# A change to a kernel

A Trainium2 kernel in Tile. Each change is traced through the code before it is run; then its result is given, and at the end why.

## The inputs

From the reference program:

~~~python
kernel_name = 'mk_decoder_postln_d2_seqx_r8_a44d4e'
~~~

The reference program's inputs, by name, type and shape:

~~~text
x: float32 [32, 128, 128]
ctx_1024: float32 [32, 128, 128]
mask_BxS2_bk0: bool [32, 128]
mask_Bx1xSxS2_ik1: int32 [32, 1, 128, 128]
L0_attn_Wk: float32 [128, 128]
L0_attn_Wv: float32 [128, 128]
L0_attn_Wr: float32 [128, 128]
L0_attn_Wo: float32 [128, 128]
L0_attn_spatial_decay: float32 [128]
L0_attn_spatial_first: float32 [128]
L0_attn_mix_k: float32 [128]
L0_attn_mix_v: float32 [128]
L0_attn_mix_r: float32 [128]
L0_xattn_sa_wq: float32 [128, 1024]
L0_xattn_sa_wk: float32 [128, 1024]
L0_xattn_sa_wv: float32 [128, 1024]
L0_xattn_sa_wo: float32 [1024, 128]
L0_xattn_sa_bo: float32 [128]
L0_xattn_ca_wq: float32 [128, 1024]
L0_xattn_ca_wk: float32 [128, 1024]
L0_xattn_ca_wv: float32 [128, 1024]
L0_xattn_ca_wo: float32 [1024, 128]
L0_xattn_ca_bo: float32 [128]
L0_xattn_ln1_g: float32 [128]
L0_xattn_ln1_b: float32 [128]
L0_xattn_ln2_g: float32 [128]
L0_xattn_ln2_b: float32 [128]
L0_xattn_ln3_g: float32 [128]
L0_xattn_ln3_b: float32 [128]
L0_xattn_fc1_w: float32 [128, 512]
L0_xattn_fc1_b: float32 [512]
L0_xattn_fc2_w: float32 [512, 128]
L0_xattn_fc2_b: float32 [128]
L0_ffn_norm_weight: float32 [128]
L0_ffn_gate_w: float32 [8, 128]
L0_ffn_w1: float32 [8, 256, 128]
L0_ffn_b1: float32 [8, 256]
L0_ffn_w2: float32 [8, 128, 256]
L0_ffn_b2: float32 [8, 128]
L1_attn_Wq: float32 [128, 128]
L1_attn_bq: float32 [128]
L1_attn_Wk: float32 [128, 128]
L1_attn_bk: float32 [128]
L1_attn_Wv: float32 [128, 128]
L1_attn_bv: float32 [128]
L1_attn_Wo: float32 [128, 128]
L1_attn_bo: float32 [128]
L1_xattn_Wq: float32 [128, 128]
L1_xattn_bq: float32 [128]
L1_xattn_Wk: float32 [128, 128]
L1_xattn_bk: float32 [128]
L1_xattn_Wv: float32 [128, 128]
L1_xattn_bv: float32 [128]
L1_xattn_Wo: float32 [128, 128]
L1_ffn_gate_w: float32 [8, 128]
L1_ffn_w1: float32 [8, 128, 448]
L1_ffn_w2: float32 [8, 448, 128]
L1_ffn_w3: float32 [8, 128, 448]
~~~

## The kernel

This version passes the check below. Parts that the changes do not touch are left out, as marked.

~~~python
from contextlib import ExitStack
import numpy as np
import concourse.bass as bass
import concourse.tile as tile
from concourse import mybir
from concourse.masks import make_identity
F32 = mybir.dt.float32
FR = mybir.dt.float32r
BF = mybir.dt.bfloat16
U8 = mybir.dt.uint8
I32 = mybir.dt.int32
AF = mybir.ActivationFunctionType
ALU = mybir.AluOpType
AX = mybir.AxisListType
PSUM = bass.MemoryType.PSUM
NEG = -3.4028234663852886e38
G = 4
GT = G * 128
# ... lines 19 to 29 stand in the diff
           ap="e", ok="pt", ares="cs", oT="v", xwo="pt", mi="xb", m="msk", cx="xs", cc="v", xt="pt", xr="v", xp="e",
           xres="cs", pre="big", turn="xs", turnw="v", kT="xs", kh="x", kl="cs", hot="xs", d="big", w="e", hh="e", hl="qk",
           w2="pt", eo="big", kres="v", mx0="xs", mx1="cs", s0="msk", s1="xb", x="x")
BANKS = dict(mm=3, S=2, PT=2, PV=1)
BANK = dict(xT="PT", rproj="mm", rout="mm", vproj="PT", q="mm", k="mm", scores="S", pT="PT", pv="PV",
            oproj="mm", fc1="mm", fc2="S", logits="mm", logitsT="PT", cT="PT", hid="mm", outp="S", b2="PT", bank="PV",
            v9="mm", rope="mm", cross0="mm", cross1="S", mrow="PT", norm="PT", oT="S", aout="PT", one="mm", silu0="mm",
            silu1="S", xout="PT", turn="PT", turnw="PT", count="PT", disp0="S", disp1="mm", h1="mm", h3="S", h13="mm", eo="PT",
            eo0="PT", comb="mm")
L5 = dict(load=-2, pre=0, route=0, hid=4, outp=5, turn=5, post=6, done=7)
L6 = dict(pre=0, rope=2, v=3, part=5, spill=12, take=16, smax=19, mrow=19, mread=4, probs=29, values=30,
          norm=32, oproj=34, done=38)
L7 = dict(pre=1, one=2, v=3, part=4, spill=9, mask=13, take=13, probs=14, values=16, oproj=18, ln=22, done=24)
# ... lines 43 to 49 stand in the diff
    def __getitem__(self, k):
        return self.get()[k]
class Net:
    def __init__(self, ctx, tc, a, ngroups):
        self.ctx, self.tc, self.nc, self.a, self.ng = ctx, tc, tc.nc, a, ngroups
        nc = self.nc
        self.cst = ctx.enter_context(tc.tile_pool(name="cst", bufs=1))
        self.wp = ctx.enter_context(tc.tile_pool(name="wp", bufs=1))
        self.ps = ctx.enter_context(tc.tile_pool(name="ps", bufs=1, space=PSUM))
# ... lines 59 to 64 stand in the diff
        make_identity(nc, self.ident)
        self.identb = self.cst.tile([128, 128], BF, name="identb")
        nc.gpsimd.tensor_copy(self.identb, self.ident)
        self.mhalf = self.cst.tile([128, G], F32, name="mhalf")
        nc.gpsimd.memset(self.mhalf, -0.5)
        self.rev = self.cst.tile([128, 8], F32, name="rev")
        nc.gpsimd.iota(self.rev, [[-1, 8]], base=8, channel_multiplier=0,
                       allow_small_or_imprecise_dtypes=True)
    def pst(self, use):
        tag = BANK[use]
        return self.ps.tile([128, 512], F32, name=tag, tag=tag, bufs=BANKS[tag])
    def t(self, use, shape=None, dt=F32, p=128):
        tag = TAG[use]
        return self.wk.tile([p] + (shape or [GT]), dt, name=tag, tag=tag, bufs=BUFS[tag])
    def tok(self, tag):
        return self.t(tag, [G, 128])
    def row(self, key, n=128, pool=None):
        t = (pool or self.cst).tile([128, n], F32, name="row_" + key)
        self.nc.sync.dma_start(out=t, in_=self.a[key].partition_broadcast(128))
        return t
    def col(self, key, n=1, pool=None):
        t = (pool or self.cst).tile([128, n], F32, name="col_" + key)
        self.nc.sync.dma_start(out=t, in_=self.a[key])
        return t
    def w8(self, dt=F32):
        return self.wp.tile([128, 2064], dt, name="w8", tag="w8", bufs=W8)
    def load(self, dst, key, lo=0):
        n = dst.shape[-1]
        self.nc.sync.dma_start(out=dst, in_=self.a[key][:, lo:lo + n])
        return dst
    def halves(self, st, hi, lo):
        self.nc.scalar.copy(hi, st)
        self.nc.gpsimd.tensor_tensor(lo, st, hi.bitcast(F32), ALU.subtract)
    def split_slab(self, key, lo=0, n=1024, t=None):
        if t is None:
            t = self.w8(FR)
        hi, lw = t[:, 0:n], t[:, n:2 * n]
        for c in range(0, n, 512):
            m = min(512, n - c)
            st = self.wp.tile([128, 512], F32, name="wst", tag="wst", bufs=1)[:, :m]
            self.nc.sync.dma_start(out=st, in_=self.a[key][:, lo + c:lo + c + m])
            self.halves(st, hi[:, c:c + m], lw[:, c:c + m])
        return hi, lw
    def split(self, src, tag):
        nc = self.nc
        hi, lo = self.t(tag, dt=FR), self.t(tag, dt=FR)
        nc.scalar.copy(hi, src)
        nc.vector.tensor_tensor(lo, src, hi.bitcast(F32), ALU.subtract)
        return hi, lo
    def mm3(self, out, wh, wl, xh, xl):
        mm = self.nc.tensor.matmul
# ... lines 116 to 136 stand in the diff
        return x
    def putx(self, g, x, final=False, queue=None):
        if final:
            d = self.a["out"][g * G:(g + 1) * G].rearrange("b s d -> s b d")
        else:
            self.stage[g] += 1
            d = self.src[g] = self.dp.tile([128, G, 128], F32, name=f"x{self.stage[g]}_{g}")
        (queue or self.nc.sync).dma_start(out=d, in_=x)
    def xT_ps(self, x):
        t = self.pst("xT")
        for b in range(G):
            self.nc.tensor.transpose(t[:, b * 128:(b + 1) * 128], x[:, b, :], self.ident)
        return t
    def ln(self, r, eps, gb=None, act=False):
        nc = self.nc
        R = range(r.shape[1])
        st = self.sm.tile([128, G, 6], F32, name="bst")
        mv = self.sm.tile([128, G, 2], F32, name="bmv")[:, 0:len(R)]
        for b in R:
            nc.vector.bn_stats(st[:, b, :], r[:, b, :])
        for b in R:
            nc.vector.bn_aggr(mv[:, b, :], st[:, b, :])
        rs = self.rsq(mv[:, :, 1], eps)
        if act:
            nm = self.sm.tile([128, G], F32, name="bnm")
            nc.gpsimd.tensor_tensor(nm, mv[:, :, 0], rs, ALU.mult)
            nc.gpsimd.tensor_scalar(nm, nm, -1.0, 0.0, ALU.mult, ALU.add)
        def apply(x=None):
            if x is None:
                x = self.tok("y")
            for b in R:
                if act:
                    nc.scalar.activation(x[:, b, :], r[:, b, :], AF.Identity, bias=nm[:, b:b + 1], scale=rs[:, b:b + 1])
                elif gb is None:
# ... lines 171 to 185 left out
    def rwkv_setup(self):
# ... lines 187 to 189 left out
        t = self.w8()
# ... lines 191 to 202 left out
    def rwkv_parts(self, g, done, cuts=1):
        nc, a = self.nc, self.a
        st = {}
# ... lines 206 to 208 left out
        C = [slice(c * n, c * n + n) for c in range(cuts)]
        fl = lambda t: t.rearrange("p b s -> p (b s)")
        def some(*names):
            t = self.w8()
            for i, m in enumerate(names):
                st[m] = r3(t[:, i * 516:i * 516 + (516 if m in ("zb", "za", "sb", "sa") else GT)])
        def load(c):
            src = a["xT"].rearrange("d (b s) -> d b s", s=128)[:, g * G:(g + 1) * G, :]
            if c.start == 0:
                some("xT", "xx", "er", "v")
            xT, xx = st["xT"][:, c], st["xx"][:, c]
            nc.gpsimd.memset(xx[0:32, :, 0:1], 0.0)
            nc.gpsimd.memset(xx[32:64, :, 127:128], 0.0)
            nc.sync.dma_start(out=xT, in_=src[:, c])
# ... lines 223 to 225 left out
        def mix(c):
            if c.start == 0:
                some("m0", "m1", "m2", "eku")
            xT, xx = st["xT"][:, c], st["xx"][:, c]
            eng.tensor_tensor(xx, xx, xT, ALU.subtract)
            for i in range(3):
                nc.vector.scalar_tensor_tensor(st[f"m{i}"][:, c], xx, self.rone[:, i:i + 1], xT, ALU.mult, ALU.add)
        def proj(c):
            if c.start == 0:
                some("zb", "za", "sb", "sa")
            zb = st["zb"][:, c]
            nc.gpsimd.memset(zb[:, :, 0:1], 0.0)
            nc.gpsimd.memset(st["za"][:, c, 0:1], 0.0)
            for i in range(3):
                p = r3(self.pst("rproj"))[:, c]
                nc.tensor.matmul(out=p, lhsT=self.rw[:, i * 128:(i + 1) * 128], rhs=st[f"m{i}"][:, c],
                                 start=True, stop=True)
                if i == 0:
                    nc.scalar.activation(zb[:, :, 1:129], p, AF.Exp)
                    nc.scalar.activation(st["eku"][:, c], p, AF.Exp, bias=self.ru)
                elif i == 1:
                    nc.scalar.copy(st["v"][:, c], p)
                else:
                    nc.scalar.activation(st["er"][:, c], p, AF.Exp, scale=-1.0)
# ... lines 250 to 264 left out
        def out(c):
            if c.start == 0:
                st["r"] = self.tok("rres")
            o = self.pst("rout").rearrange("p (b d) -> p b d", d=128)
# ... lines 269 to 282 left out
        parts = (load, mix, proj, scan, ratio, out, post)
        return [(i + 0.5 * k, lambda f=f, c=c: f(c)) for i, f in enumerate(parts) for k, c in enumerate(C)]
    def xattn_w(self, n, i):
        w = {"gb": (self.row(f"ln{i}_g"), self.row(f"ln{i}_b"))}
        ks = ("wq", "wk", "wv")
        if self.spare is None:
            for k in ks:
                w[k] = self.split_slab(f"{n}_{k}")
        else:
            t = {k: self.w8(FR) for k in ks}
            for c in range(0, 1024, 512):
                for k in ks:
                    x = self.load(self.t("wstage"), f"{n}_{k}", c)
# ... lines 296 to 298 left out
        if self.spare is None:
            t = self.w8()
# ... lines 301 to 305 left out
    def xattn_units(self, g, getw, kv, done):
        nc = self.nc
        w = Later(getw)
        st = {}
        def load():
            st["x"] = self.hand.pop(g) if g in self.hand else self.getx(g)
            if kv:
# ... lines 313 to 315 left out
        def pre():
            st["xh"], st["xl"] = self.split(self.xT_ps(st.pop("x")), "sx")
            st["kh"], st["kl"] = self.split(st.pop("c"), "sc") if kv else (st["xh"], st["xl"])
            msk = self.t("mask0")
            nc.gpsimd.tensor_scalar(msk, st.pop("mu"), NEG, 0.0, ALU.mult, ALU.add)
            st["msk"] = msk
            st["v"] = {}
        def vproj(half, b):
            f = slice(half * 512, half * 512 + 512)
            t = slice(b * 128, (b + 1) * 128)
            vp = self.pst("vproj")
            self.mm3(vp, st["kh"][:, t], st["kl"][:, t], w["wv"][0][:, f], w["wv"][1][:, f])
            v = self.t("v")
            (nc.scalar.copy if b % 2 else nc.vector.tensor_copy)(v, vp)
            st["v"][half, b] = v
        def proj(p):
            f = slice(p * 128, (p + 1) * 128)
            qp = self.pst("q")
            self.mm3(qp, w["wq"][0][:, f], w["wq"][1][:, f], st["xh"], st["xl"])
            qk = self.t("qk", [2, GT])
            qt, kt = qk[:, 0, :], qk[:, 1, :]
            nc.scalar.copy(qt, qp)
            kp = self.pst("k")
            self.mm3(kp, w["wk"][0][:, f], w["wk"][1][:, f], st["kh"], st["kl"])
            nc.vector.tensor_copy(kt, kp)
            st["q", p] = qt, kt
        def scores(p):
# ... lines 343 to 355 stand in the diff
                mx = self.sm.tile([128, G], F32, name="mx")
                nm = self.sm.tile([128, G], F32, name="nm")
                su = self.sm.tile([128, G], F32, name="su")
                ri = self.sm.tile([128, G], F32, name="ri")
                for b in range(G):
                    t = slice(b * 128, (b + 1) * 128)
                    self.seen = nc.vector.tensor_tensor_reduce(e[:, t], s[h][:, t], msk[:, t], 1.0, NEG, ALU.add,
                                                               ALU.max, mx[:, b:b + 1])
                nc.gpsimd.tensor_scalar(nm, mx, -0.125, 0.0, ALU.mult, ALU.add)
                for b in range(G):
                    t = slice(b * 128, (b + 1) * 128)
                    nc.scalar.activation(e[:, t], e[:, t], AF.Exp, bias=nm[:, b:b + 1], scale=0.125,
# ... lines 368 to 399 stand in the diff
            if p % 2 == 0:
# ... lines 401 to 406 stand in the diff
            x = st.pop("x")
            st["xb"] = self.tok("sxb")
            nc.gpsimd.tensor_tensor(st["xb"], x, w["bo"].unsqueeze(1).to_broadcast([128, G, 128]), ALU.add)
        def oproj():
            o = self.pst("oproj").rearrange("p (b d) -> p b d", d=128)
            for b in range(G):
                for p in range(8):
                    nc.tensor.matmul(out=o[:, b, :], lhsT=st["ot", p // 4][:, p % 4, b * 128:(b + 1) * 128],
                                     rhs=w["wo"][:, p * 128:(p + 1) * 128], start=p == 0, stop=p == 7)
            res = self.tok("sres")
            nc.vector.tensor_tensor(res, o, st["xb"], ALU.add)
# ... lines 418 to 425 stand in the diff
                    u.append((LAG["v0"] + b // 2, lambda b=b: vproj(0, b)))
            if p < 4:
                u.append((LAG["v1"], lambda b=p: vproj(1, b)))
            if p == 5:
                u += [(LAG["pv"], again), (LAG["pv"] + 1, bias)]
            if p == 7:
                u += [(LAG["oproj"], oproj), (LAG["oproj"] + 1, lambda: done(st["ln"]()))]
            units.append(u)
        return units
    def ctx_load(self, g):
        t = self.t("ctx")
        self.nc.sync.dma_start(out=t, in_=self.a["ctxT"][:, g * GT:(g + 1) * GT])
        return t
    def fc_w(self):
        w = {"gb": (self.row("ln3_g"), self.row("ln3_b"))}
        self.wx = self.w8(FR)
        w["f1"] = self.split_slab("fc1_w", 0, 512, self.wx)
        w["f2"] = self.load(self.w8()[:, 0:512] if self.spare2 is None else self.spare2, "fc2_w")
        w["b1"] = self.col("fc1_b", 4)
        w["b2"] = self.row("fc2_b")
        return w
    def fc_parts(self, g, getw, done):
        nc = self.nc
        w = Later(getw)
        st = {}
        def load():
            st["x"] = self.getx(g)
        def pre():
            x = st["x"]
            st["xh"], st["xl"] = self.split(self.xT_ps(x), "fx")
            xb = self.tok("fxb")
            nc.gpsimd.tensor_tensor(xb, x, w["b2"].unsqueeze(1).to_broadcast([128, G, 128]), ALU.add)
            st["xb"] = xb
        def fc1(f):
            c = slice(f * 128, (f + 1) * 128)
            hp = self.pst("fc1")
# ... lines 462 to 465 left out
        def fc2():
            o = self.pst("fc2").rearrange("p (b d) -> p b d", d=128)
# ... lines 468 to 471 left out
            res = self.tok("fres")
            nc.vector.tensor_tensor(res, o, st["xb"], ALU.add)
            st["ln"] = self.ln(res, 1e-5, w["gb"])
            st["x1"] = self.tok("x1")
            nc.sync.dma_start(out=st["x1"], in_=self.x1[g])
        def post():
            res = self.tok("fres2")
            nc.vector.tensor_tensor(res, st["ln"](), st["x1"], ALU.add)
            st["ln"] = self.ln(res, 1e-5)
        return [load, pre] + [lambda f=f: (fc1(f), fc1(f + 1)) for f in (0, 2)] + [fc2, post,
                                                                                         lambda: done(st["ln"]())]
    def top2(self, v):
        nc, sm = self.nc, self.sm
        n = v.shape[1]
        e8 = [128, n, 8]
        rev = self.rev.unsqueeze(1).to_broadcast(e8)
        oh, mx = [], []
        for i in range(2):
# ... lines 490 to 492 left out
            nc.vector.tensor_tensor(eq, v, m.unsqueeze(2).to_broadcast(e8), ALU.is_equal)
# ... lines 494 to 497 left out
            nc.vector.tensor_tensor(o, eq, c.unsqueeze(2).to_broadcast(e8), ALU.is_equal)
            oh.append(o)
            mx.append(m)
# ... lines 501 to 505 left out
    def logits(self, gw, xh, xl, lg):
        nc = self.nc
        lp = self.pst("logits")
        self.mm3(lp[0:8, :], gw[0], gw[1], xh, xl)
        lt = self.t("lt", p=8)
        nc.scalar.copy(lt, lp[0:8, :])
        tp = self.pst("logitsT")
        for b in range(G):
            nc.tensor.transpose(tp[:, b * 8:b * 8 + 8], lt[:, b * 128:(b + 1) * 128], self.ident[0:8, 0:8])
        nc.vector.tensor_copy(lg, tp[:, 0:G * 8].rearrange("p (b e) -> p b e", e=8))
    def gate_w(self, key):
        nc = self.nc
        t = self.col(key, 8)
        hi = self.cst.tile([128, 8], FR, name=key + "h")
        lo = self.cst.tile([128, 8], FR, name=key + "l")
# ... lines 521 to 533 left out
    def moe_units(self, g, getw, done):
        nc, sm = self.nc, self.sm
        w = Later(getw)
        st = {}
        def load():
            st["x"] = self.getx(g)
        def pre():
            x = st.pop("x")
# ... lines 542 to 552 left out
            th = self.t("mx1" if g % 2 else "mx0", dt=FR)
            tl = self.t("mx1" if g % 2 else "mx0", dt=FR)
# ... lines 555 to 560 left out
        def route():
# ... lines 562 to 572 left out
            nc.vector.tensor_tensor(c, o1, p[:, 0, :].unsqueeze(2).to_broadcast([128, G, 8]), ALU.mult)
            nc.vector.tensor_tensor(o2, o2, p[:, 1, :].unsqueeze(2).to_broadcast([128, G, 8]), ALU.mult)
            nc.vector.tensor_tensor(c, c, o2, ALU.add)
            st["c"] = c
        def turn_c():
            c = st["c"]
            tp = self.pst("cT")
            for b in range(G):
                nc.tensor.transpose(tp[0:8, b * 128:(b + 1) * 128], c[:, b, :], self.ident)
            ct = self.t("ct8", p=8)
            nc.scalar.copy(ct, tp[0:8, :])
            st["ct"] = ct
        def hid(e):
            hs = []
            for i in range(2):
                k = e * 2 + i
                hi, lo = w["w1"][k // 8]
                f = slice(k % 8 * 128, k % 8 * 128 + 128)
                hp = self.pst("hid")
# ... lines 592 to 594 left out
                hs.append(h)
            st["h", e] = hs
        def outp(e):
            hs = st.pop(("h", e))
            o = self.pst("outp").rearrange("p (b d) -> p b d", d=128)
# ... lines 600 to 608 left out
        def post():
            o = self.pst("b2").rearrange("p (b d) -> p b d", d=128)
# ... lines 611 to 613 left out
            res = self.tok("mres")
            nc.vector.tensor_tensor(res, o, st["acc"], ALU.add)
            st["ln"] = self.ln(res, 1e-5)
        units = []
        for e in range(8):
            u = [(L5["hid"], lambda e=e: hid(e)), (L5["outp"], lambda e=e: outp(e))]
            if e == 0:
                u = [(L5["load"], load), (L5["pre"], pre), (L5["route"], route), (L5["turn"], turn_c)] + u
            if e == 7:
                u += [(L5["post"], post), (L5["done"], lambda: done(st["ln"]()))]
            units.append(u)
# ... lines 625 to 632 left out
    def scratch(self, k):
        if self.dst is None:
            self.dst = []
            for i in range(3):
                d = self.dp.tile([64, 2, 8, 2, GT], BF, name=f"d_st{i}")
                self.nc.sync.dma_start(out=d[48:64], in_=self.a["pad_bf"])
                self.dst.append(d)
# ... lines 640 to 651 left out
    def stack(self, d, h, slab=False):
        if slab:
            s = self.wp.tile([128, 4128], BF, name="w8", tag="w8", bufs=W8)
# ... lines 655 to 660 left out
    def pad9(self):
        self.v9 = []
        t = self.w8()
        self.more9(t[:, 768:2064])
        return t[:, 0:768]
    def more9(self, t):
        for k in range(min(t.shape[1] // VT, V9 * G - len(self.v9))):
# ... lines 668 to 671 left out
            self.v9.append((v, c))
    def values9(self, j, v, ps, ob, last):
# ... lines 674 to 676 left out
        calls = []
        for par in range(2):
            c = (pq * 2 + par) * 128
            for k in range(4):
                h = 2 * (pq * 4 + k) + par
                calls.append((o[k * 32:k * 32 + WV, c:c + 128], v[:, h * 9:h * 9 + WV], ps[par][:, k * 128:(k + 1) * 128],
                              dict(start=True, stop=True, tile_position=(0, k * 32))))
        self.block(calls, last)
        ob = ob or self.t("ob")
        nc.scalar.copy(ob[:, pq * 256:pq * 256 + 256], o[:, pq * 256:pq * 256 + 256])
        return ob
    def bank(self):
        if self.pvz is None:
            self.pvz = self.pst("bank")
            self.nc.vector.memset(self.pvz, 0.0)
        return self.pvz
    def v9proj(self, g, b, kh, kl, wh, wl, bv):
        vp = self.pst("v9")
        t = slice(b * 128, (b + 1) * 128)
        self.mm3(vp[:, 0:128], kh[:, t], kl[:, t], wh, wl)
        k = (g + 1) % V9 * G + b
        if k >= len(self.v9):
            self.more9(self.w8())
# ... lines 700 to 713 left out
    def att_units(self, g, getw, done):
        nc, sm = self.nc, self.sm
        w = Later(getw)
        st = {}
        b3 = lambda t: t.rearrange("p (b s) -> p b s", s=128)
        bc = lambda t: t.unsqueeze(1).to_broadcast([128, G, 128])
        def load():
            st["x"] = self.getx(g)
        def pre():
            st["xh"], st["xl"] = self.split(self.xT_ps(st.pop("x")), "ax")
        def rope(i, half):
            n = 2 * i + 1 - half
            f = slice(n * 128, n * 128 + 128)
            qp = self.pst("rope")
# ... lines 728 to 731 left out
            if half:
                nc.gpsimd.tensor_tensor(t, t, st.pop(("t", i)), ALU.add)
            st["t", i] = t
        def part(i):
            if i == 0:
                st["p"] = self.parts()
            self.parts3(st.pop(("t", i)), [st["p"][:, a, i, :] for a in range(3)], self.t("ar"), i == 1)
        def spill():
            st["d"] = self.spill(g, st.pop("p"))
        def take(h):
            st["s", h] = self.stack(st["d"], h, g > 1 and h == 0)
        def vproj(b):
            st["v", b] = self.v9proj(g, b, st["xh"], st["xl"], w["w"][0][:, 512:640], w["w"][1][:, 512:640], w["bv"])
        def cross(j, l):
            b, pq = j // 2, j % 2
            t = slice(b % 2 * 128, b % 2 * 128 + 128)
            sk = st["s", b // 2]
            s = [self.pst("cross1" if l else "cross0") for _ in range(2)]
            calls = []
            for k in range(4):
                for par in range(2):
                    p = slice(par * 64, par * 64 + 64)
                    calls.append((s[par][:, k * 128:(k + 1) * 128], sk[p, pq * 4 + k, l, t],
                                  sk[p, pq * 4 + k, 1 - l, t], dict(start=True, stop=True)))
            self.block(calls)
# ... lines 757 to 765 left out
        def mrow(h):
            tp = self.pst("mrow")
            nc.tensor.transpose(tp[0:32, 0:128], st["mx"][:, h].rearrange("p a q b -> p (a q b)"), self.ident)
# ... lines 769 to 772 left out
        def mwrite(h):
            d = self.dp.tile([2, 32, 128], BF, name="d_m", tag="d_m", bufs=4)
            nc.sync.dma_start(out=d.rearrange("a r i -> r a i"), in_=st.pop(("m", h)))
            st["m", h] = d
        def mread(h):
            d = st.pop(("m", h))
# ... lines 779 to 781 left out
        def probs(j):
            s = cross(j, 1)
            st["p", j] = []
            for par in range(2):
                p = self.t("ap")
                st["last", j] = nc.scalar.activation(p, s[par], AF.Exp, scale=8 ** -0.5)
                st["p", j].append(p)
        def values(j):
            st["ob", j // 2] = self.values9(j, st["v", j // 2], st.pop(("p", j)), st.get(("ob", j // 2)),
                                              st.pop(("last", j)))
        def norm(b):
            ob = st.pop(("ob", b))
            tp = self.pst("norm")
            for s in range(4):
                nc.tensor.transpose(tp[:, s * 128:(s + 1) * 128], ob[:, s * 128:(s + 1) * 128], self.ident)
# ... lines 797 to 801 left out
            nc.vector.tensor_tensor(st["ok"][:, b], tv[:, :, 0:8], r.unsqueeze(2).to_broadcast([128, 16, 8]), ALU.mult)
        def again():
            st["x"] = self.getx(g)
        def bias():
            st["res"] = self.tok("ares")
            nc.gpsimd.tensor_tensor(st["res"], st.pop("x"), bc(w["bo"]), ALU.add)
        def oproj():
            tp = self.pst("oT")
            for b in range(G):
                nc.tensor.transpose(tp[:, b * 128:(b + 1) * 128], st["ok"][:, b].rearrange("p h d -> p (h d)"),
                                    self.ident)
            oT = self.t("oT")
            nc.scalar.copy(oT, tp)
            o = self.pst("aout").rearrange("p (b d) -> p b d", d=128)
# ... lines 816 to 818 left out
            res = st.pop("res")
            nc.vector.tensor_tensor(res, o, res, ALU.add)
            st["ln"] = self.ln(res, 1e-5, act=True)
        units = []
        for j in range(8):
            h, odd = j // 4, j % 2
            u = [(L6["smax"], lambda j=j: smax(j)), (L6["probs"], lambda j=j: probs(j), 2),
                 (L6["values"], lambda j=j: values(j), 1)]
            if j == 0:
                u += [(0, load), (L6["pre"], pre), (L6["spill"], spill)]
                u += [(L6["v"] + 2 * b, lambda b=b: vproj(b)) for b in range(G)]
# ... lines 830 to 832 left out
            if j % 4 == 0:
                u.append((L6["take"], lambda h=h: take(h)))
# ... lines 835 to 837 left out
            if odd:
                u.append((L6["norm"], lambda b=j // 2: norm(b)))
            if j == 5:
                u += [(L6["norm"] - 2, again), (L6["norm"], bias)]
            if j == 7:
                o = L6["oproj"]
                u += [(o, oproj), (L6["done"], lambda: done(st["ln"](), nc.scalar))]
            units.append([p if len(p) > 2 else (*p, -p[0]) for p in u])
        return units
    def xat_w(self):
        w = {}
        if not hasattr(self, "wx"):
            self.wx = self.w8(FR)
# ... lines 851 to 857 left out
    def xat_units(self, g, getw, done):
        nc = self.nc
        w = Later(getw)
        st = {}
# ... lines 862 to 868 left out
        def mask():
            st["m"] = self.t("m", [G, 128], BF)
            nc.vector.tensor_scalar(st["m"], st.pop("mi"), 0.0, -1e9, ALU.is_equal, ALU.mult)
        def pre():
            st["xh"], st["xl"] = self.split(self.xT_ps(st.pop("x")), "cx")
            st["kh"], st["kl"] = self.split(st.pop("c"), "cc")
        def one(i, xh, xl):
            f = slice(i * 128, i * 128 + 128)
            qp = self.pst("one")
# ... lines 878 to 881 left out
        def part(i):
            if i == 0:
                st["p"] = self.parts()
            self.parts3(st.pop(("t", i)), [st["p"][:, a, i, :] for a in range(3)], self.t("xr"), i == 1)
        def spill():
            st["d"] = self.spill(g + self.ng, st.pop("p"))
        def take(h):
            st["s", h] = self.stack(st["d"], h)
        def vproj(b):
            st["v", b] = self.v9proj(g + self.ng, b, st["kh"], st["kl"], w["w"][0][:, 256:384], w["w"][1][:, 256:384],
                                     w["bv"])
        def probs(j):
            b, pq = j // 2, j % 2
            t = slice(b % 2 * 128, b % 2 * 128 + 128)
            s = [self.pst("silu1" if j % 2 else "silu0") for _ in range(2)]
            for par in range(2):
                nc.tensor.matmul(out=s[par], lhsT=self.identb,
                                 rhs=st["m"][:, b, :].unsqueeze(1).to_broadcast([128, 4, 128]), start=True, stop=False)
            calls = []
            for k in range(4):
                for par in range(2):
                    r = slice(par * 64, par * 64 + 64)
                    calls.append((s[par][:, k * 128:(k + 1) * 128], st["s", b // 2][r, pq * 4 + k, 1, t],
                                  st["s", b // 2][r, pq * 4 + k, 0, t], dict(start=False, stop=k == 3)))
            self.block(calls)
            ps = []
            for par in range(2):
                p = self.t("xp")
                nc.scalar.activation(p, s[par], AF.Tanh, scale=0.5 * 8 ** -0.5)
                st["last", j] = nc.vector.scalar_tensor_tensor(p, p, 1.0, s[par], ALU.add, ALU.mult)
                ps.append(p)
            st["p", j] = ps
        def values(j):
            st["ob", j // 2] = self.values9(j, st["v", j // 2], st.pop(("p", j)), st.get(("ob", j // 2)),
                                              st.pop(("last", j)))
        def oproj(b):
            ob = st.pop(("ob", b))
            if b == 0:
                st["op"] = self.pst("xout").rearrange("p (b d) -> p b d", d=128)
# ... lines 921 to 925 left out
            if b == G - 1:
                res = self.tok("xres")
                nc.vector.tensor_tensor(res, st["op"], st["x"], ALU.add)
                st["ln"] = self.ln(res, 1e-5)
        units = []
        for j in range(8):
            u = [(L7["probs"], lambda j=j: probs(j), 2), (L7["values"], lambda j=j: values(j), 1)]
            if j == 0:
                u += [(0, load), (L7["pre"], pre), (L7["spill"], spill), (L7["mask"] - 2, mload), (L7["mask"], mask)]
                u += [(L7["v"] + b, lambda b=b: vproj(b)) for b in range(G)]
# ... lines 936 to 938 left out
            if j % 4 == 0:
                u.append((L7["take"], lambda h=j // 4: take(h)))
            if j % 2:
                u.append((L7["oproj"], lambda b=j // 2: oproj(b)))
            if j == 7:
                u += [(L7["ln"], lambda: st.update(y=st["ln"]())), (L7["done"], lambda: done(st["y"]))]
            units.append([p if len(p) > 2 else (*p, -p[0]) for p in u])
        return units
    def cap_w(self):
# ... lines 948 to 954 left out
        w["slot"] = self.cst.tile([128, 8, CAP], F32, name="slot")
        nc.gpsimd.iota(w["slot"], [[0, 8], [1, CAP]], base=1, channel_multiplier=0,
# ... lines 957 to 959 left out
    def presplit(self, key, i, d):
        nc = self.nc
        t = self.t("pre", [2, 1024], FR)
        for c in range(0, 1024, 512):
            st = self.wp.tile([128, 512], F32, name="wst", tag="wst", bufs=1)
# ... lines 965 to 967 left out
    def cap_w13(self, w, i):
        t = self.w8(FR)[:, 0:2048].rearrange("p (z c) -> p z c", z=2)
        self.nc.sync.dma_start(out=t.bitcast(F32), in_=w["d13"][i])
        w["w13"].append((t[:, 0, :], t[:, 1, :]))
    def turn(self, c, use):
        nc = self.nc
        tp = self.pst(use)
        for k in range(3):
            n = min(3, 8 - 3 * k) * CAP
            nc.tensor.transpose(tp[0:n, k * 128:k * 128 + 128], c[:, k * 3 * CAP:k * 3 * CAP + n], self.ident)
        t = self.t(use, [384])
        nc.scalar.copy(t[0:3 * CAP, 0:256], tp[0:3 * CAP, 0:256])
        nc.vector.tensor_copy(t[0:2 * CAP, 256:384], tp[0:2 * CAP, 256:384])
        return t
    def cap_sg(self, sg, getw, done):
        nc, sm = self.nc, self.sm
        w = Later(getw)
        st = {}
        NB = 2 * G
        e8 = lambda t: t.unsqueeze(2).to_broadcast([128, NB, 8])
        def load(i):
            st["x", i] = self.getx(2 * sg + i)
        def pre(i):
            x = st.pop(("x", i))
            st["T", i] = self.split(self.xT_ps(x), "kT")
            xf = x.rearrange("p b d -> p (b d)")
            xh = self.t("kh", dt=FR)
            xl = self.t("kl", dt=FR)
            nc.scalar.copy(xh, xf)
            nc.gpsimd.tensor_tensor(xl, xf, xh.bitcast(F32), ALU.subtract)
            st["k", i] = xh, xl
        def logit(i):
            if i == 0:
                st["lg"] = sm.tile([128, NB, 8], F32, name="r_lg", bufs=1)
            self.logits(w["g"], *st.pop(("T", i)), st["lg"][:, i * G:(i + 1) * G, :])
        def route():
            lg = st.pop("lg")
            mx = sm.tile([128, NB], F32, name="r_mx", bufs=1)
            nc.vector.reduce_max(mx, lg, AX.X)
            nc.vector.tensor_tensor(lg, lg, e8(mx), ALU.subtract)
            nc.scalar.activation(lg, lg, AF.Exp)
            s = sm.tile([128, NB], F32, name="r_s", bufs=1)
            nc.vector.reduce_sum(s, lg, AX.X)
            nc.vector.reciprocal(s, s)
            nc.vector.tensor_tensor(lg, lg, e8(s), ALU.mult)
            (o1, o2), _ = self.top2(lg)
            m = sm.tile([128, NB, 8], F32, name="r_m", bufs=1)
            mb = sm.tile([128, NB, 8], BF, name="r_mb", bufs=1)
            nc.vector.tensor_tensor(m, o1, o2, ALU.add)
            nc.vector.tensor_copy(mb, m)
            cp = self.pst("count")
            nc.tensor.matmul(out=cp[:, 0:NB * 8], lhsT=w["tri"], rhs=mb.rearrange("p b e -> p (b e)"),
                             start=True, stop=True)
            cnt = cp[:, 0:NB * 8].rearrange("p (b e) -> p b e", e=8)
            kept = sm.tile([128, NB, 8], F32, name="r_k", bufs=1)
            nc.vector.scalar_tensor_tensor(kept, cnt, float(CAP), m, ALU.is_le, ALU.mult)
            pos = sm.tile([128, NB, 8], F32, name="r_pos", bufs=2)
            nc.vector.tensor_tensor(pos, cnt, kept, ALU.mult)
            pr = sm.tile([128, NB, 8], F32, name="r_pr", bufs=2)
            nc.vector.tensor_tensor(pr, lg, kept, ALU.mult)
            st["pos"], st["pr"] = pos, pr
        def onehot(bb):
            d = self.t("hot", [8, CAP], FR)
            nc.vector.tensor_tensor(d, w["slot"], st["pos"][:, bb, :].unsqueeze(2).to_broadcast([128, 8, CAP]),
                                    ALU.is_equal)
            return d
# ... lines 1034 to 1041 stand in the diff
                nc.tensor.matmul(out=p, lhsT=part[:, b * 128:(b + 1) * 128], rhs=d, start=True, stop=True)
                for lo, n in ((0, 4), (4, 4)) if z else ((0, 6), (6, 2)):
                    k = z * 8 + lo
                    (nc.vector.tensor_copy if z else nc.scalar.copy)(
                        st["d"][k // 6][:, k % 6:k % 6 + n, bb, :],
                        p[:, lo * CAP:(lo + n) * CAP].rearrange("p (e c) -> p e c", c=CAP))
        def weigh(bb):
            c = self.t("w", [8, CAP])
            nc.vector.tensor_tensor(c, onehot(bb).bitcast(F32),
                                    st["pr"][:, bb, :].unsqueeze(2).to_broadcast([128, 8, CAP]), ALU.mult)
            st["ct", bb] = self.turn(c.rearrange("p e c -> p (e c)"), "turnw")
        def w13(k):
            hi, lo = w["w13"][k // 8]
            f = slice(k % 8 * 128, k % 8 * 128 + 128)
            return hi[:, f], lo[:, f]
        N = NB * CAP
        def hid(e, fs):
            xh, xl = (st["d"][k // 6][:, k % 6].rearrange("p b c -> p (b c)") for k in (e, 8 + e))
            for f in fs:
                n = 128 if f < 3 else 64
                p1 = self.pst("h1" if f < 3 else "h13")
                self.mm3(p1[:, 0:N], *w13(e * 7 + f), xh, xl)
                if f < 3:
                    p3 = self.pst("h3")
                    self.mm3(p3[:, 0:N], *w13(e * 7 + 4 + f), xh, xl)
                    h3 = p3[:, 0:N]
# ... lines 1068 to 1072 left out
                hh = self.t("hh", [N], FR)
                if f == 0:
                    st["hl", e] = self.t("hl", [4, N], FR)
                hl = st["hl", e][:, f, :]
                nc.scalar.copy(hh, s)
                nc.gpsimd.tensor_tensor(hl, s, hh.bitcast(F32), ALU.subtract)
                st.setdefault(("h", e), []).append((hh, hl))
        def w2load(e):
            st["w2", e] = [self.t("w2", dt=FR) for z in range(2)]
            for z in range(2):
                nc.sync.dma_start(out=st["w2", e][z].bitcast(F32), in_=w["w2"][e // 2, :, z, e % 2 * 512:e % 2 * 512 + 512])
        def outp(e):
            if e == 0:
                st["eo"] = [self.t("eo", [G, 8, CAP]) for q in range(2)]
            w2 = st.pop(("w2", e))
            o = self.pst("eo" if sg else "eo0")
            hs = st.pop(("h", e))
            prods = []
            for f, (hh, hl) in enumerate(hs):
                wh, wl = (t[:, f * 128:f * 128 + 128] for t in w2)
                prods += [(wh, hh), (wl, hh)]
                if f:
                    prods.append((w2[0][:, f * 128 - 128:f * 128], hs[f - 1][1]))
            prods.append((w2[0][:, f * 128:f * 128 + 128], hl))
            for n, (a_, b_) in enumerate(prods):
                nc.tensor.matmul(out=o[:, 0:N], lhsT=a_, rhs=b_, start=n == 0, stop=n == len(prods) - 1)
            ov = o[:, 0:N].rearrange("p (q b c) -> p q b c", q=2, c=CAP)
            for q in range(2):
                nc.vector.tensor_copy(st["eo"][q][:, :, e, :], ov[:, q])
        def combine(bb):
            i, b = bb // G, bb % G
            if b == 0:
                st["res", i] = self.tok("kres")
            es = self.turn(st["eo"][i][:, b].rearrange("p e c -> p (e c)"), "turn")
            ct = st.pop(("ct", bb))
            o = self.pst("comb")
            for k in range(3):
                n = min(3 * CAP, 8 * CAP - k * 3 * CAP)
                nc.tensor.matmul(out=o[:, 0:128], lhsT=ct[0:n, k * 128:k * 128 + 128],
                                 rhs=es[0:n, k * 128:k * 128 + 128], start=k == 0, stop=k == 2)
            nc.vector.tensor_tensor(st["res", i][:, b, :], o[:, 0:128], st["x", i][:, b, :], ALU.add)
            if b == G - 1:
                st["ln", i] = self.ln(st.pop(("res", i)), 1e-5)
        def post(i):
            done(2 * sg + i, st.pop(("ln", i))())
        return dict(load=load, pre=pre, logit=logit, route=route, dispatch=dispatch, weigh=weigh, hid=hid, w2load=w2load,
                    outp=outp, combine=combine, post=post)
    def cap_units(self, nsg, getw, done):
        D = L8["start"]
        P = [dict(self.cap_sg(sg, getw, done), first=sg == 0) for sg in range(nsg)]
        units = [[] for _ in range(9 * nsg + 1)]
# ... lines 1124 to 1139 left out
        def expert(p, e):
# ... lines 1141 to 1145 left out
            for b in (((2 * e - 8, 2 * e - 7) if e > 3 else ()) if p["first"] else (e,)):
                p["weigh"](b)
        for sg in range(nsg + 1):
            u = units[9 * sg]
            u.append((D, lambda sg=sg: mixed(sg)))
            if sg < nsg:
                p = P[sg]
                for i in range(2):
                    u += [(i, lambda p=p, i=i: p["load"](i)), (i + L8["pre"], lambda p=p, i=i: p["pre"](i)),
                          (i + L8["logit"], lambda p=p, i=i: p["logit"](i)),
                          (D + i + L8["load"], lambda p=p, i=i: p["load"](i))]
                u.append((L8["route"], p["route"]))
                u += [(D + 1 + e, lambda p=p, e=e: expert(p, e)) for e in range(8)]
        return units
def pipeline(items):
    for _, _, f in sorted(items, key=lambda z: (round(z[0], 3), z[1])):
        f()
def build(tc, a, ngroups=8, first=0, last=8):
    with ExitStack() as ctx:
# ... lines 1165 to 1167 left out
        on = lambda k: first <= k < last
        put = lambda k, g: lambda x, queue=None: n.putx(g, x, k == last - 1, queue)
# ... lines 1170 to 1172 left out
        n.x1 = [a["x0tok"][:, g * G:(g + 1) * G, :] for g in R] if first else [None] * ngroups
# ... lines 1174 to 1179 left out
        def place(us, at, step=1):
            for i, u in enumerate(us):
                for lag, f, *rank in u:
                    items.append((at + (i + lag) * step, rank[0] if rank else lag, f))
        def ahead(at, f):
            if at < 0:
                f()
            else:
                items.append((at, 0, f))
        N = 8 * ngroups
        first_unit = {}
        at = 0
# ... lines 1192 to 1210 left out
        if on(3):
            u = first_unit[3]
            FCS = [FC[k] for k in ("load", "pre", "fc1", "fc1", "fc2", "post", "done")]
# ... lines 1214 to 1217 left out
        if on(4):
            u = first_unit[4]
            ahead(u - AHEAD[4], lambda: load(4))
            ahead(u + 2, lambda: w[4].update(w2=n.load(n.w8()[:, 0:2048], "moe_w2")))
# ... lines 1222 to 1243 left out
def prep(i):
# ... lines 1245 to 1247 left out
    d = {
        "xtok": c(i["x"].transpose(1, 0, 2)),
        "xT": c(i["x"].transpose(2, 0, 1).reshape(128, 4096)),
# ... lines 1251 to 1256 left out
    for n in ("sa", "ca"):
        for k in ("wq", "wk", "wv"):
            d[f"{n}_{k}"] = c(i[f"L0_xattn_{n}_{k}"])
# ... lines 1260 to 1322 left out
~~~

## The check

Each version is built for the chip and then run in the instruction-level simulator with its race detector on. The run must end, and the outputs must be finite and agree with the reference within bounds. A version can fail by a data race, a semaphore race, a deadlock, NaN or inf, wrong values, a read of memory that it has not written, or a refusal by the build. The simulator fills memory that was never written with NaN and refuses most reads of bytes that still belong to an earlier tile. Tile gives a tile its slot at its first write; tiles of one tag take their slots in the order in which the code first writes them, while other ready work may be reordered; a deadlock over slots is found when the kernel is built.

## Change 1, to the kernel above

~~~diff
--- before.py
+++ after.py
@@ -19,11 +19,11 @@
 SHIFT = {1: 0, 2: 0, 3: 4, 4: 0, 5: -24, 6: 8, 7: 0}
 CUTS = 2
 CAP = 40
-W8 = 8
+W8 = 7
 V9 = 5
 WV = 24
 VT = 15 * 9 + WV
-BUFS = dict(big=4, v=8, qk=3, e=6, pt=4, xs=4, cs=5, xb=2, msk=2, res=2, x=4)
+BUFS = dict(big=5, v=8, qk=3, e=6, pt=4, xs=4, cs=5, xb=2, msk=2, res=2, x=4)
 TAG = dict(y="x", rres="res", wstage="xs", sx="xs", sc="cs", mask0="msk", v="v", qk="qk", e="e", p="pt",
            o="big", sxb="xb", sres="res", ctx="res", fx="xs", fxb="v", fh="big", fres="res", x1="x", fres2="res", lt="res",
            mt="res", acc="xb", ct8="msk", mh="v", mres="res", parts="qk", stack="big", ob="v", ax="cs", at="pt", ar="pt",
@@ -43,7 +43,8 @@
 L8 = dict(pre=3, logit=4, route=8, load=7, start=11)
 FC = dict(load=-11, pre=-10, fc1=-8, fc2=-7, post=-6, done=-5)
 AHEAD = {2: 8, 3: 32, 4: 24, 5: 20, 6: 40, 7: 164}
-LAG = dict(pre=1, proj=2, v0=1, v1=6, scores=3, values=5, pv=6, oproj=7)
+DRAIN = 3
+LAG = dict(pre=1, proj=2, v0=1, v1=6, scores=3, pv=6, oproj=7)
 class Later:
     def __init__(self, get):
         self.get = get
@@ -59,6 +60,7 @@
         self.sm = ctx.enter_context(tc.tile_pool(name="sm", bufs=3))
         self.dp = ctx.enter_context(tc.tile_pool(name="dp", bufs=1, space=bass.MemoryType.DRAM))
         self.hand = {}
+        self.toturn, self.topv = [], []
         self.last = self.seen = self.pvz = self.dst = self.spare = self.spare2 = None
         self.wk = ctx.enter_context(tc.tile_pool(name="wk", bufs=1))
         self.ident = self.cst.tile([128, 128], F32, name="ident")
@@ -116,21 +118,50 @@
         mm(out=out, lhsT=wh, rhs=xh, start=True, stop=False)
         mm(out=out, lhsT=wh, rhs=xl, start=False, stop=False)
         mm(out=out, lhsT=wl, rhs=xh, start=False, stop=True)
-    def block(self, calls, waits=None):
-        mm, tc = self.nc.tensor.matmul, self.tc
+    def block(self, calls, *waits):
+        tc = self.tc
+        def mm(out, lhsT, rhs, more):
+            if more is None:
+                return self.nc.tensor.transpose(out, lhsT, rhs)
+            return self.nc.tensor.matmul(out=out, lhsT=lhsT, rhs=rhs, **more)
         dep = lambda i, of, kind: tc.add_manual_dep(
             i, of.name, mybir.DependencyInfo(kind, mybir.DependencyReason.DATA), reason="block")
         for n, (out, w, x, more) in enumerate(calls):
             if n == 0:
-                i = mm(out=out, lhsT=w, rhs=x, **more)
-                if waits is not None:
-                    dep(i.ins, waits.ins, mybir.DependencyClass.Sync)
+                i = mm(out, w, x, more)
+                for z in waits:
+                    dep(i.ins, z.ins, mybir.DependencyClass.Sync)
             else:
                 with tc.high_priority():
-                    i = mm(out=out, lhsT=w, rhs=x, **more)
+                    i = mm(out, w, x, more)
             if self.last is not None:
                 dep(i.ins, self.last.ins, mybir.DependencyClass.NoSync)
             self.last = i
+    def joint(self, first=(), *waits, hold=True):
+        turn = self.toturn.pop(0) if self.toturn and len(self.toturn) >= (2 if hold else 1) else None
+        val = self.topv.pop(0) if self.topv and len(self.topv) >= (1 if hold else 1) else None
+        waits = [z for z in waits if z is not None]
+        first, turns, values = list(first), [], []
+        if turn:
+            waits.append(turn[0])
+            turns = turn[1]()
+        if val:
+            waits.append(val[0])
+            values = val[1]()
+        self.block(first + turns + values, *waits)
+        if turn:
+            turn[2]()
+        if val:
+            val[2]()
+    def half_turns(self, pts, es):
+        calls = []
+        for h in range(2):
+            for b in range(G):
+                for z in range(2):
+                    r = slice(z * 64, z * 64 + 64)
+                    calls.append((pts[z][:, (h * G + b) * 64:(h * G + b) * 64 + 64], es[h][r, b * 128:(b + 1) * 128],
+                                  self.ident[r, r], None))
+        return calls
     def getx(self, g):
         x = self.tok("x")
         self.nc.sync.dma_start(out=x, in_=self.src[g])
@@ -343,13 +374,13 @@
             qt, kt = st.pop(("q", p))
             msk = st["msk"]
             s = [self.pst("scores") for _ in range(2)]
-            calls = []
+            first = []
             for b in range(G):
                 t = slice(b * 128, (b + 1) * 128)
                 for h in range(2):
                     r = slice(h * 64, h * 64 + 64)
-                    calls.append((s[h][:, t], qt[r, t], kt[r, t], dict(start=True, stop=True)))
-            self.block(calls, self.seen)
+                    first.append((s[h][:, t], qt[r, t], kt[r, t], dict(start=True, stop=True)))
+            self.joint(first, self.seen)
             es = []
             for h in range(2):
                 e = self.t("e")
@@ -368,32 +399,33 @@
                                          accum_out=su[:, b:b + 1])
                 nc.vector.reciprocal(ri, su)
                 e3 = e.rearrange("p (b j) -> p b j", j=128)
-                nc.gpsimd.tensor_tensor(e3, e3, ri.unsqueeze(2).to_broadcast([128, G, 128]), ALU.mult)
+                i = nc.gpsimd.tensor_tensor(e3, e3, ri.unsqueeze(2).to_broadcast([128, G, 128]), ALU.mult)
                 es.append(e)
-            st["e", p] = es
-        def values(p):
-            es = st.pop(("e", p))
             pts = []
-            for h in range(2):
-                pt = self.pst("pT")
-                for b in range(G):
-                    t = slice(b * 128, (b + 1) * 128)
-                    nc.tensor.transpose(pt[:, t], es[h][:, t], self.ident)
-                ptt = self.t("p")
-                i = nc.vector.tensor_copy(ptt, pt) if h else nc.scalar.copy(ptt, pt)
-                pts.append(ptt)
-            st["pt", p] = pts, i
-        def pv(p):
-            pts, last = st.pop(("pt", p))
-            o = self.pst("pv")
+            def turns():
+                pts.extend(self.pst("pT") for _ in range(2))
+                return self.half_turns(pts, es)
+            def copies():
+                ts = [self.t("p") for _ in range(2)]
+                for h in range(2):
+                    for z in range(2):
+                        d = ts[h].rearrange("p (b z i) -> p b z i", z=2, i=64)[:, :, z, :]
+                        s_ = pts[z][:, h * 256:h * 256 + 256].rearrange("p (b i) -> p b i", i=64)
+                        last = (nc.vector.tensor_copy if h else nc.scalar.copy)(d, s_)
+                self.topv.append((last, lambda: pv(p, lambda h, b: ts[h][:, b * 128:b * 128 + 128]), lambda: keep(p)))
+            self.toturn.append((i, turns, copies))
+        def pv(p, pt):
+            o = st["o", p] = self.pst("pv")
             calls = []
             for b in range(G):
                 t = slice(b * 128, (b + 1) * 128)
                 for h in range(2):
                     c = (p % 4) * 128 + h * 64
-                    calls.append((o[h * 64:h * 64 + 64, t], st["v"][p // 4, b][:, c:c + 64], pts[h][:, t],
+                    calls.append((o[h * 64:h * 64 + 64, t], st["v"][p // 4, b][:, c:c + 64], pt(h, b),
                                   dict(start=True, stop=True)))
-            self.block(calls, last)
+            return calls
+        def keep(p):
+            o = st.pop(("o", p))
             if p % 4 == 0:
                 st["ot", p // 4] = self.t("o", [4, GT])
             ot = st["ot", p // 4][:, p % 4, :]
@@ -401,6 +433,8 @@
                 nc.scalar.copy(ot, o)
             else:
                 nc.vector.tensor_copy(ot, o)
+            if p == 7:
+                st["all"] = True
         def again():
             st["x"] = self.getx(g)
         def bias():
@@ -418,8 +452,9 @@
             st["ln"] = self.ln(res, 1e-5, w["gb"])
         units = []
         for p in range(8):
-            u = [(LAG["proj"], lambda p=p: proj(p)), (LAG["scores"], lambda p=p: scores(p)),
-                 (LAG["values"], lambda p=p: values(p)), (LAG["pv"], lambda p=p: pv(p))]
+            u = [(LAG["proj"], lambda p=p: proj(p)), (LAG["scores"], lambda p=p: scores(p))]
+            if kv and g == self.ng - 1 and p > 7 - DRAIN:
+                u.append((LAG["scores"] + DRAIN, lambda: self.joint(hold=False)))
             if p == 0:
                 u += [(0, load), (LAG["pre"], pre)]
                 for b in range(G):
@@ -1034,8 +1069,7 @@
         def dispatch(bb):
             i, b = bb // G, bb % G
             if bb == 0:
-                st["d"] = [self.t("d", [6, NB, CAP], FR) for _ in range(2)]
-                st["d"].append(self.w8(FR)[:, 0:6 * NB * CAP].rearrange("p (k b c) -> p k b c", b=NB, c=CAP))
+                st["d"] = [self.t("d", [6, NB, CAP], FR) for _ in range(3)]
             d = onehot(bb).rearrange("p e c -> p (e c)")
             for z, part in enumerate(st["k", i]):
                 p = self.pst("disp1" if z else "disp0")[:, 0:8 * CAP]
~~~

### Trace

1. Hunks in order.
 - `W8` 8→7 and `big` 4→5: pool `wp` tag `w8` (2064 × 4 = 8256 B) and pool `wk` tag `big`.
 - `LAG` loses `values`; `DRAIN = 3` is added.
 - `self.toturn, self.topv`: two Python queues, shared by groups and layers.
 - `block` takes several waits and accepts transposes. New `joint` chains scores, turns and values. New `half_turns` writes two PT banks.
 - `scores` calls `joint` and queues turns. The old `values` goes, and `pv` splits into `pv` and `keep`.
 - Unit list: the values and pv items go, and drain items are added for the last cross group.
 - `dispatch`: the third `d` tile moves from `w8` to `big`.

2. Space. `w8` loses 8256 B per partition. `big` gains one slot, whose largest visible tiles are `[4, GT]` F32 and `[2, 1024]` FR, 8192 B each. The sum shrinks by 64 B on these figures.

3. `d` in `big`. Per supergroup there are 3 `d` tiles and 2 `eo` tiles, which makes 5 slots where it was 2+2 of 4. `w13(k)` reaches k = 55, so it uses `w["w13"][0..6]`, 7 slabs, equal to the new `W8`. Shape `[6, NB, CAP]` is unchanged, so `st["d"][k // 6][:, k % 6]` still indexes properly for k up to 15. The order inside `mixed` is left out.

4. `half_turns` geometry. `es[h][r, b*128:...]` is 64 partitions × 128 columns, and `self.ident[r, r]` is 64 × 64 on the same partitions, so each output is 128 × 64. The column is (h·4+b)·64, at most 448+64 = 512, one bank. `copies` reads `pts[z][:, h*256:h*256+256]` as (b i) and writes `(b z i)[:, :, z, :]`, so query z·64+i of block b lands at b·128+z·64+i. That is the right transpose. Do two row tiles meet in one bank? Row half z writes only `pts[z]`, a tile of its own, which meets the rule the Trainium skill's PSUM page gives for different row tiles.

5. Trips of `joint`. At `scores(0)` and `scores(1)` fewer than two turns are queued, so nothing pops. `scores(2)` pops turn 0, and `copies` then queues value 0. `scores(3)` pops turn 1 and value 0. In general `scores(k)` issues its scores, then turns of k−2, then pv of k−3, all in one `block`.

6. Is `keep(7)` done before `oproj`? In a non-final group, pair 7 is finished by the scores three units later, at unit 7+3+3 = 13, and `oproj` is at 7+7 = 14. For the final cross group, drains stand at 11, 12 and 13: turn 6 with pv 5, turn 7 with pv 6, then pv 7. Closed by `LAG["oproj"]` = 7. `SHIFT[2]` is 0, which is consistent with cross attention feeding the end of self attention; the placing lines are left out.

7. Order inside the block. Each instruction after the first gets `dep(i.ins, self.last.ins, ...NoSync)`. Hence pv(k−3) can be issued on TensorE only after all 16 turns of k−2, and those only after the scores. Previously `values(p)` (unit lag 5) used plain transposes outside any block, one `pT` bank per h, and pv was a block of its own at lag 6.

8. PT has two slots (`BANKS` PT=2), shared in self attention by `xT`, `vproj` and `pT`. `half_turns` iterates z innermost, so both `pts` tiles are first written before either is copied out; `turn[2]()`, which makes the copies, comes after the whole block. Turns therefore need both PT slots at once. Can another PT holder depend on the values behind the turns?

9. Run time 9 of the first self-attention group (unit 0 at time 0), with the next group's first unit at 8 (8 units per group, matching `N = 8 * ngroups`). Items sort by time, then lag:
 - lag 1: next group's `pre`, `vproj(0, 0)`, `vproj(0, 1)`, since `LAG["v0"] + b // 2` is 1 for b = 0 and 1;
 - lag 2: `proj(7)`;
 - lag 3: `scores(6)`, whose block holds turns of 4 and pv(3);
 - lag 6: this group's `vproj(1, 3)`.

10. Tag `v` has 8 slots. Written before time 9: `v[0, 0..3]` at times 1, 1, 2, 2 and `v[1, 0..2]` at 6, 7, 8. That is 7. The next group's `vproj(0, 0)` takes the eighth. `vproj(0, 1)` writes its PT bank with `mm3`, and its copy `nc.scalar.copy(v, vp)` needs a ninth slot.

11. Which `v` tile can be released? `v[1, *]` waits for pairs 4 to 7, later. Each `v[0, b]` is read by pairs 0 to 3, because `st["v"][p // 4, b]` is used for every b in pv(3). The new group's own `v` is read later still. So the ninth slot needs pv(3), which sits at the tail of the block of `scores(6)`.

12. Follow the cycle. PT tiles are first written in code order: `vproj(0, 0)`, `vproj(0, 1)`, then `pts[0]`, `pts[1]`. The first frees its bank after its vector copy, and `pts[0]` can take that. `pts[1]` needs the bank of `vproj(0, 1)`. That bank is freed by the scalar copy into `v`; the copy needs a slot from pv(3); pv(3) is chained after the turns that write `pts[1]`. Closed cycle: pts[1] → vproj copy → v release → pv(3) → pts[1].

13. Can reordering break it? Moving pv(3) ahead is barred by the NoSync chain. Giving `pts[1]` a bank before `vproj(0, 1)` is barred by first-write order within a tag. Taking `vproj(1, 3)` earlier would only use another `v` slot, and it too comes later in order. No freedom is left.

14. The same test on the old order: at time 9, `values(4)` needed PT banks one after another, so the single bank freed by `vproj(0, 0)` served h=0, was copied out, then served h=1. pv(3) followed at lag 6 and released `v[0, *]`. The tight `v` count was harmless there, and becomes a cycle only because turns hold two PT banks and precede pv in the chain.

15. Remaining places. Transposes use F32 inputs with an F32 identity, legal as in `xT_ps`. `copies` run on ScalarE and VectorE into `pt` tiles, no GpSimd PSUM access. The last `copies` instruction is the waited one for h=1; the ScalarE copies for h=0 are separate reads of `ts[0]`, covered by Tile's own dependency on the tile. `W8` = 7 against prefetch of two attention layers may add stalls; the loading times are left out and no verdict rests on them.

16. Weighing: the cycle of step 12 arises in the first self-attention group and does not depend on timing. Numerics and bounds look sound but would not be reached. The forecast is a deadlock over the PT and `v` slots, expected to be found while the kernel is built.

Verdict before the run: it deadlocks (chance of passing: 9 in 100).

### Result

The version deadlocked.

~~~text
DeadlockException: Deadlock detected!
Tile wst_6061 (needed by I-6062, InstDMACopy from kernel.py::107) is waiting for a slot of tag 'wst' (without tag= or offset=, a tile's tag is its name) of pool 'wp' (bufs=1); all of that tag's slots are held by wst_6057.
Tile mu8_2501 (needed by I-2502, InstDMACopy from kernel.py::346) is waiting for a slot of tag 'mu8' (without tag= or offset=, a tile's tag is its name) of pool 'sm' (bufs=1); all of that tag's slots are held by mu8_1612.
Tile msk_1721 (needed by I-1722, InstTensorScalarPtr from kernel.py::351) is waiting for a slot of tag 'msk' (without tag= or offset=, a tile's tag is its name) of pool 'wk' (bufs=2); all of that tag's slots are held by msk_255, msk_832.
Tile v_844 (needed by I-845, InstTensorCopy from kernel.py::360) is waiting for a slot of tag 'v' (without tag= or offset=, a tile's tag is its name) of pool 'wk' (bufs=8); all of that tag's slots are held by v_261, v_267, v_297, v_303, v_619, v_712, v_816, v_838.
Tile PT_860 (needed by I-871, InstMatmult from kernel.py::125) is waiting for a slot of tag 'PT' (without tag= or offset=, a tile's tag is its name) of pool 'ps' (bufs=2); all of that tag's slots are held by PT_840, PT_859.
Tile qk_1148 (needed by I-1149, InstTensorCopy from kernel.py::368) is waiting for a slot of tag 'qk' (without tag= or offset=, a tile's tag is its name) of pool 'wk' (bufs=3); all of that tag's slots are held by qk_1056, qk_850, qk_956.
Tile mm_1247 (needed by I-1248, InstMatmult from kernel.py::118) is waiting for a slot of tag 'mm' (without tag= or offset=, a tile's tag is its name) of pool 'ps' (bufs=3); all of that tag's slots are held by mm_1144, mm_1150, mm_1241.
Tile w8_1828 (needed by I-1829, InstMemset from kernel.py::268) is waiting for a slot of tag 'w8' (without tag= or offset=, a tile's tag is its name) of pool 'wp' (bufs=7); all of that tag's slots are held by w8_1603, w8_1707, w8_202, w8_203, w8_204, w8_714, w8_85.
[cut]
~~~

## Trying a fix

Step 12 names this cycle. `v_844`, wanted by the copy I-845, finds all 8 `v` slots held; `PT_860`, wanted by the transpose I-871, finds `PT_840` and `PT_859`. The repair puts pv(3), which does not read these turns, ahead of them in the chain.

~~~diff
--- before.py
+++ after.py
@@ -149,5 +149,5 @@
             waits.append(val[0])
             values = val[1]()
-        self.block(first + turns + values, *waits)
+        self.block(first + values + turns, *waits)
         if turn:
             turn[2]()
~~~

pv(3) now follows the scores directly, reads `pt` tiles copied by the previous `joint`, and releases `v[0, *]`. The copy of `vproj(0, 1)` then frees the second PT bank for `pts[1]`. No slot count or space total changes. The `w8` line should clear with the stall, but `W8` = 7 and `big` in later layers rest on left-out lines, as do the `fxb` tiles in tag `v`; a hidden second deadlock there is the main risk. Chance of passing: 72 in 100.

The patched version deadlocked.

~~~text
DeadlockException: Deadlock detected!
Tile w8_14211 (needed by I-14212, InstDMACopy from kernel.py::95) is waiting for a slot of tag 'w8' (without tag= or offset=, a tile's tag is its name) of pool 'wp' (bufs=7); all of that tag's slots are held by w8_10644, w8_11485, w8_11494, w8_6056, w8_6065, w8_6074, w8_6083.
Tile wst_14663 (needed by I-14664, InstDMACopy from kernel.py::1000) is waiting for a slot of tag 'wst' (without tag= or offset=, a tile's tag is its name) of pool 'wp' (bufs=1); all of that tag's slots are held by wst_14659.
Tile PT_13027 (needed by I-13046, InstMatmult from kernel.py::125) is waiting for a slot of tag 'PT' (without tag= or offset=, a tile's tag is its name) of pool 'ps' (bufs=2); all of that tag's slots are held by PT_13018, PT_13026.
[cut]
~~~

### A second try, on top of the first

The first fault is gone; one it hid shows, in another layer. Creation numbers match a cross-attention `scores` right after `vproj(0, 3)`: `PT_13018` is its bank, `PT_13026` is `pts[0]`, and `PT_13027` is `pts[1]`, first written by I-13046. Four `v[1, *]` of the old group and four `v[0, *]` of the new one fill `v`. The FC `fxb` likely takes a slot at this point (the placing lines are left out), so the copy of `vproj(0, 3)` waits. `fxb` ends at `fc2`, whose S bank comes after scores chained behind these turns; `v[1, *]` ends at pv(7), also behind them. The `w8_14211` and `wst_14663` waits likely follow from the stall; the rest is cut. Here `fxb` leaves `v`. Tag `e` has the same size and room: turns of k-2 release two tiles before `scores(k)` needs theirs.

~~~diff
--- before.py
+++ after.py
@@ -26,5 +26,5 @@
 BUFS = dict(big=5, v=8, qk=3, e=6, pt=4, xs=4, cs=5, xb=2, msk=2, res=2, x=4)
 TAG = dict(y="x", rres="res", wstage="xs", sx="xs", sc="cs", mask0="msk", v="v", qk="qk", e="e", p="pt",
-           o="big", sxb="xb", sres="res", ctx="res", fx="xs", fxb="v", fh="big", fres="res", x1="x", fres2="res", lt="res",
+           o="big", sxb="xb", sres="res", ctx="res", fx="xs", fxb="e", fh="big", fres="res", x1="x", fres2="res", lt="res",
            mt="res", acc="xb", ct8="msk", mh="v", mres="res", parts="qk", stack="big", ob="v", ax="cs", at="pt", ar="pt",
            ap="e", ok="pt", ares="cs", oT="v", xwo="pt", mi="xb", m="msk", cx="xs", cc="v", xt="pt", xr="v", xp="e",
~~~

With `fxb` in `e`, the eight `v` slots cover both groups and `vproj(0, 3)` frees its bank. In `e` the peak is four live score tiles, `fxb` and one of the next pair; the sixth slot suffices until the turns release two. Space is unchanged. Risks are the left-out `fh` tiles in `big`, which could tie `fc2` to `oproj`, and the later `w8` loads with seven slots. Chance of passing: 72 in 100.

The patched version passed the check.

The run confirms that both deadlocks are gone and that the outputs agree; it was not on a chip. The reorder cures the first cycle and keeps the joint block, at the price that turns of k-2 now wait behind pv(k-3). `fxb` gives up `v` for `e`, sharing six slots with the score tiles. The second cause leaned on left-out placing and `fc2` lines, and no run tested the `fxb` line alone.

## Why change 1 failed

The rule is the given one: tiles of a tag are first written in code order, each once a slot is free, so, unless another slot of the tag can come free, no instruction that releases a slot may be ordered behind one that waits for it. In the kernel before the change, `values(p)` copied each `pT` bank out before filling the next, so one free bank sufficed.

The second fault obeys the same rule in cross attention. Its eight `v` slots cover one group's `v[1, *]` and the next group's `v[0, *]` exactly, so a tile of another layer in that tag likely makes a projection hold its `PT` bank until readers behind the turns are done. There pv(4), the value product in that block, reads `v[1, *]` but is not its last reader, so the new order inside the block cannot help.

The trace in hindsight. The forecast was right, and step 12 decided it, with the counts of steps 10 and 11. Steps 9 to 11 count only the attention's own `v` tiles, which is enough for the first cycle; `fxb="v"`, printed in `TAG`, was not weighed, and the second deadlock likely came from it. One wording is false: step 15 calls the ScalarE copies for h=0 reads of `ts[0]`, but they read `pts` and write `ts[0]`; its point that Tile's own dependency on the tile covers them stands. The group spacing in step 9 was inferred from `N = 8 * ngroups`, because the placing lines are left out; the first result supports it. Steps 3 and 15 left the order in `mixed` and the loading times open. The patched version passed with `W8` = 7, `big` = 5 and `half_turns` untouched, so neither these counts nor the numerics fail the check.

To carry over. When a change makes one ordered block hold several slots of a tag at once and puts a releasing reader behind their first writes, in that block or a later one, count that tag's earlier holders and check whether any of them waits for what that reader releases. Count every user of the awaited tag, those of neighbouring layers included.
